# Prologue rework of a fused attention and FFN kernel: earlier input loads, an unrolled DMA queue, setup work moved from Pool to Vector, and filler matmuls on the tensor engine

A Trainium2 kernel in raw Bass, reviewed for correctness before it was run.

## The reference

~~~python
import numpy as np
import jax
import jax.numpy as jnp
def _softmax(x, axis=-1):
    return jax.nn.softmax(x, axis=axis)
def _gelu(x):
    return jax.nn.gelu(x, approximate=True)
def _silu(x):
    return jax.nn.silu(x)
def _sigmoid(x):
    return jax.nn.sigmoid(x)
def _layernorm(x, axis=-1, eps=1e-05):
    m = jnp.mean(x, axis=axis, keepdims=True)
    v = jnp.var(x, axis=axis, keepdims=True)
    return (x - m) / jnp.sqrt(v + eps)
def _scatter_add(tgt, idx, src, axis=0):
    return tgt.at[idx].add(src)
def _segment_sum(src, seg, n):
    return jax.ops.segment_sum(src, seg, n)
kernel_name = 'mk_seq_postln_d1_jaxref_r8_f6368e'
def setup_inputs(seed: int=0):
    np.random.seed(seed)
    _w = jnp.asarray
    def _L0_attn_setup():
        import jax, jax.numpy as jnp
        import numpy as np
        N_HEAD = 16
        N_EMBD = 128
        key = jax.random.key(seed)
        k1, k2 = jax.random.split(key)
        x = jax.random.normal(k1, (2, 256, N_EMBD), dtype=jnp.float32)
        w_qkv = jax.random.normal(k2, (N_EMBD, 3 * N_EMBD), dtype=jnp.float32) * N_EMBD ** (-0.5)
        return {'x': x, 'w_qkv': w_qkv}
    _L0_attn_in = _L0_attn_setup()
    def _L0_ffn_setup():
        import jax, jax.numpy as jnp
        import numpy as np
        DIM = 128
        HIDDEN = 384
        SCALE = 1.0 / 127.0
        def _dequant(w_int, dtype):
            return w_int.astype(dtype) * jnp.asarray(SCALE, dtype)
        key = jax.random.key(seed)
        k_x, k_g, k_u, k_d = jax.random.split(key, 4)
        x = jax.random.normal(k_x, (4, 256, DIM), dtype=jnp.float32)
        w_gate = jax.random.randint(k_g, (HIDDEN, DIM), -127, 128, dtype=jnp.int32)
        w_up = jax.random.randint(k_u, (HIDDEN, DIM), -127, 128, dtype=jnp.int32)
        w_down = jax.random.randint(k_d, (DIM, HIDDEN), -127, 128, dtype=jnp.int32)
        return {'x': x, 'w_gate': w_gate, 'w_up': w_up, 'w_down': w_down}
    _L0_ffn_in = _L0_ffn_setup()
    _d = {'L0_attn_x': _L0_attn_in['x'], 'L0_attn_w_qkv': _L0_attn_in['w_qkv'], 'L0_ffn_w_gate': _L0_ffn_in['w_gate'], 'L0_ffn_w_up': _L0_ffn_in['w_up'], 'L0_ffn_w_down': _L0_ffn_in['w_down']}
    _x0 = _d['L0_attn_x']
    _d['L0_attn_x'] = jax.random.normal(jax.random.fold_in(jax.random.key(seed), 1), (8, 512, 128), dtype=_x0.dtype)
    del _x0
    return _d
def reference(L0_attn_x, L0_attn_w_qkv, L0_ffn_w_gate, L0_ffn_w_up, L0_ffn_w_down):
    def _L0_attn_ref(x, w_qkv):
        import jax, jax.numpy as jnp
        import numpy as np
        N_HEAD = 16
        N_EMBD = 128
        B, T, C = x.shape
        H = N_HEAD
        D = C // H
        qkv = x @ w_qkv
        q, k, v = jnp.split(qkv, 3, axis=2)
        q = q.reshape(B, T, H, D).transpose(0, 2, 1, 3)
        k = k.reshape(B, T, H, D).transpose(0, 2, 1, 3)
        v = v.reshape(B, T, H, D).transpose(0, 2, 1, 3)
        att = jnp.einsum('bhtd,bhsd->bhts', q, k) / np.sqrt(D).astype(np.float32)
        causal = jnp.tril(jnp.ones((T, T), dtype=bool))
        att = jnp.where(causal, att, -jnp.inf)
        att = jax.nn.softmax(att, axis=-1)
        out = jnp.einsum('bhts,bhsd->bhtd', att, v)
        return out.transpose(0, 2, 1, 3).reshape(B, T, C)
    def _L0_ffn_ref(x, w_gate, w_up, w_down):
        import jax, jax.numpy as jnp
        import numpy as np
        DIM = 128
        HIDDEN = 384
        SCALE = 1.0 / 127.0
        def _dequant(w_int, dtype):
            return w_int.astype(dtype) * jnp.asarray(SCALE, dtype)
        wg = _dequant(w_gate, x.dtype)
        wu = _dequant(w_up, x.dtype)
        wd = _dequant(w_down, x.dtype)
        gate = jnp.einsum('bsd,hd->bsh', x, wg)
        up = jnp.einsum('bsd,hd->bsh', x, wu)
        h = jax.nn.silu(gate) * up
        return jnp.einsum('bsh,dh->bsd', h, wd)
    x = L0_attn_x
    x = _layernorm(x + _L0_attn_ref(x, L0_attn_w_qkv), axis=-1)
    x = _layernorm(x + _L0_ffn_ref(x, L0_ffn_w_gate, L0_ffn_w_up, L0_ffn_w_down), axis=-1)
    return x
_drawn_inputs = setup_inputs
def setup_inputs(seed=0):
    import zlib
    import numpy as np
    out = dict(_drawn_inputs(seed))
    spreads = {}
    factors = {}
    for name, (base, spread) in spreads.items():
        noise = np.random.default_rng([zlib.crc32(name.encode()), seed]).standard_normal(out[name].shape)
        drawn = base * np.exp(spread * noise) if base else spread * noise
        out[name] = jnp.asarray(drawn.astype(out[name].dtype))
    for name, factor in factors.items():
        out[name] = (out[name] * factor).astype(out[name].dtype)
    return out
~~~

## The kernel before

This version passed the check below.

Parts that the change does not touch are left out, as marked.

~~~python
from contextlib import ExitStack
import concourse.bass as bass
from concourse import mybir
F32 = mybir.dt.float32
F32R = mybir.dt.float32r
BF16 = mybir.dt.bfloat16
I32 = mybir.dt.int32
ALU = mybir.AluOpType
ACT = mybir.ActivationFunctionType
AX = mybir.AxisListType
P = 128
B, T, C = 8, 512, 128
H, D = 16, 8
HID = 384
NB = T // P
HG = 4
NG = H // HG
GROUPS = B * NG
SLOTS = 5
UNITS = 2 * SLOTS
TERMS = 4
KD = TERMS * D
KM = KD + 1
KS = KD + 3
MX = 10
LAG = 2
VW = 32
MASKED = -3.0e38
SM_SCALE = 1.0 / float(D) ** 0.5
W_SCALE = 1.0 / 127.0
EPS = 1e-5
HC = HID // P
SCR = 16 * 4
LOADED = 16 * 4
NM_LOADED = 16 * 2
def key_block_place(hh, j):
    return ((hh, 0), (HG + hh, 0), (2 * HG + hh % 2, 256 * (hh // 2)), (HG + hh, 384))[j]
def max_blocks(k):
    if k < HG:
        return [(k, 3, 0)]
    if k < 2 * HG:
        return [(k - HG, 2, 0), (k - HG, 0, 384)]
    return [(k - 2 * HG, 1, 0), (k - 2 * HG + 2, 1, 256)]
MX_PLACE = (0, 1, 2, 3, 6, 7, 8, 9, 10, 11)
NM_PLACE = 4
OT_PLACE = 5
def attention_ffn(nc, x, w_qkv, w_gate, w_up, w_down, out):
    ctx = ExitStack()
    with ctx:
        def sb(name, shape, dt):
            return ctx.enter_context(nc.sbuf_tensor(name, shape, dt))
        def sem(name):
            return ctx.enter_context(nc.semaphore(name))
        psum = ctx.enter_context(nc.psum_tensor("psum", [P, 8, 512], F32))
        st_ps = [psum[:, 0:2, :], psum[:, 2:4, :]]
        mx_ps = [psum[:, 4, :], psum[:, 5, :], psum[:, 6, :]]
        pv_ps = psum[:, 7, :]
        identf = sb("identf", [P, P], F32)
        tri_f = sb("tri_f", [P, 4, P], F32)
        tri = sb("tri", [P, 4, P], BF16)
        wqkv = sb("wqkv", [P, 3 * C], F32)
        wraw = sb("wraw", [P, 3, HID], I32)
        wdeq = sb("wdeq", [P, 3, HID], F32)
        wT = sb("wT", [P, 3, HID], F32)
        xa = [sb(f"xa{u}", [P, NB, C], F32) for u in range(2)]
        xT = sb("xT", [P, T], F32)
        res = sb("res", [P, B * NB, C], F32)
        parts = sb("parts", [P, 2, 2, T], F32)
        qx = [sb(f"qx{u}", [P, 2 * NG, T], F32) for u in range(2)]
        kx = [sb(f"kx{u}", [P, 2 * NG, T], F32) for u in range(2)]
        vx = [sb(f"vx{u}", [P, NB * H * VW + VW // 2], F32) for u in range(2)]
        nm = [sb(f"nm{u}", [P, HG, 8], F32) for u in range(2)]
        nm_parts = sb("nm_parts", [P, P], F32)
        nm_T = [sb(f"nm_T{u}", [2 * HG * NB, P], F32) for u in range(2)]
        pt = [sb(f"pt{u}", [P, UNITS, 512], F32) for u in range(2)]
        oT = sb("oT", [P, T], F32)
        rsum = sb("rsum", [P, 2 * NB * HG], F32)
        attn = sb("attn", [P, NB, C], F32)
        scr_q = [nc.dram_tensor(f"scr_q{u}", (H * D, TERMS, T), F32, kind="Internal").ap() for u in range(2)]
        scr_k = [nc.dram_tensor(f"scr_k{u}", (H * D, TERMS, T), F32, kind="Internal").ap() for u in range(2)]
        stats = sb("stats", [P, 2, NB, 6], F32)
        mv = sb("mv", [P, 2, NB, 2], F32)
        veps = sb("veps", [P, 2, NB], F32)
        rstd = sb("rstd", [P, 2, NB], F32)
        minus_half = sb("minus_half", [P, NB], F32)
        x1 = [sb(f"x1_{u}", [P, NB, C], F32) for u in range(2)]
        x1T = [sb(f"x1T{u}", [P, T], F32) for u in range(2)]
        sg = [sb(f"sg{u}", [P, T], F32) for u in range(2)]
        hid = sb("hid", [P, HC, T], F32)
        r2 = sb("r2", [P, NB, C], F32)
        yo = [sb(f"yo{u}", [P, NB, C], F32) for u in range(2)]
        x_in = [sem(f"x_in{u}") for u in range(2)]
        res_in = sem("res_in")
        w_in = sem("w_in")
        wff_in = sem("wff_in")
        ident_made = sem("ident_made")
        tri_step = sem("tri_step")
        tri_made = sem("tri_made")
        rows_set = sem("rows_set")
        v_zeroed = sem("v_zeroed")
        v_ones = sem("v_ones")
        small_set = sem("small_set")
        pool_gate = sem("pool_gate")
        dve_gate = sem("dve_gate")
        xt_made = sem("xt_made")
        xt_copied = sem("xt_copied")
        q_made = sem("q_made")
        k_made = sem("k_made")
        v_made = sem("v_made")
        v_copied = sem("v_copied")
        hi_made = sem("hi_made")
# ... lines 112 to 121 left out
        nm_loaded = sem("nm_loaded")
        st_full = sem("st_full")
        exp_done = sem("exp_done")
        diag_done = sem("diag_done")
# ... lines 126 to 151 left out
        rstd2_made = sem("rstd2_made")
        yo_made = sem("yo_made")
        x_v = x.rearrange("b (n p) c -> b p n c", p=P)
        out_v = out.rearrange("b (n p) c -> b p n c", p=P)
        def bodies(eng, body):
            with eng.Fori(0, (B - 2) // 2) as i:
                for u in range(2):
                    body(i, u, True, True)
            body((B - 2) // 2, 0, False, True)
            body((B - 2) // 2, 1, False, False)
        def fills(i, u, n):
            return i + (u + n // NG) // 2 + 1, (u + n // NG) % 2
        def whole_batches(eng, step):
            step(0, 0, True, False)
            with eng.Fori(0, (B - 4) // 2) as i:
                step(2 * i + 1, 1, False, False)
                step(2 * i + 2, 0, False, False)
            step(B - 3, 1, False, False)
            step(B - 2, 0, False, False)
            step(B - 1, 1, False, True)
        block = ctx.enter_context(nc.Block())
        @block.sync
        def _(sp):
            def x_of(b):
                return x_v[bass.ds(b, 1)].rearrange("a p n c -> (a p) n c")
            def write_parts(b, u):
                for n, scr in enumerate((scr_q[u], scr_k[u])):
                    for part, made in enumerate((hi_made, lo_made)):
                        sp.wait_ge(made, 2 * b + n + 1)
                        terms = (scr[:, 2 * part:2 * part + 2, :], scr[:, part::2, :])[n]
                        sp.dma_start(terms, parts[:, n, part, :].unsqueeze(1).to_broadcast([P, 2, T])).then_inc(scr_written, 16)
            def read_rows(b, u, g):
                half, par = g // 2, g % 2
                sp.wait_ge(scr_written, SCR * b + SCR)
                for dst, scr in ((qx[u], scr_q[u]), (kx[u], scr_k[u])):
                    src = scr.rearrange("(a e y d) r t -> a y (d r) e t", a=2, e=2, y=4, d=D)
                    for f in range(2):
                        sp.dma_start(dst[64 * f:64 * f + KD, 2 * g:2 * g + 2, :],
                                     src[half, 2 * f + par]).then_inc(qk_loaded[u][g], 16)
            def load_negmax(m, u, g):
                sp.wait_ge(nm_copied, m + 1)
                for f in range(2):
                    sp.dma_start(qx[u][64 * f + KM:64 * f + KS, 2 * g:2 * g + 2, :]
                                 .rearrange("r e (i q) -> r (e i) q", q=P),
                                 nm_T[g % 2][16 * f:16 * f + 16, :]).then_inc(nm_loaded, 16)
            for u in range(2):
                sp.sem_inc(out_stored[u], 16)
            sp.dma_start(xa[0][:], x_of(0)).then_inc(x_in[0], 16)
            sp.dma_start(wqkv[:], w_qkv).then_inc(w_in, 16)
            sp.dma_start(xa[1][:], x_of(1)).then_inc(x_in[1], 16)
            for n, w in enumerate((w_gate, w_up)):
                sp.dma_start(wraw[:, n, :].rearrange("p (c d) -> p c d", c=HC),
                             w.rearrange("(c p) d -> p c d", p=P)).then_inc(wff_in, 16)
            sp.dma_start(wraw[:, 2, :], w_down).then_inc(wff_in, 16)
            write_parts(0, 0)
            sp.wait_ge(rows_set, 2)
            for g in range(NG):
                read_rows(0, 0, g)
            load_negmax(0, 0, 0)
            load_negmax(1, 0, 1)
            write_parts(1, 1)
            sp.wait_ge(rows_set, 4)
            for g in range(2):
                read_rows(1, 1, g)
            def body(i, u, prep, more):
                b = 2 * i + u
                for n in range(NG):
                    if more or n + 2 < NG:
                        load_negmax(NG * b + n + 2, fills(i, u, n + 2)[1], (n + 2) % NG)
                    if n == 0:
                        if prep:
                            sp.wait_ge(xt_made, b + 1)
                            sp.dma_start(xa[u][:], x_of(b + 2)).then_inc(x_in[u], 16)
                        sp.dma_start(res[:, bass.ds(NB * b, NB), :], x_of(b)).then_inc(res_in, 16)
                        if more:
                            for g in (2, 3):
                                sp.wait_ge(st_full, SLOTS * NG * b)
                                read_rows(b + 1, 1 - u, g)
                    if n == 2 and prep:
                        for g in range(NG):
                            sp.wait_ge(qk_loaded[u][g], LOADED * fills(i, u, 0)[0])
                        write_parts(b + 2, u)
                    if n == 3 and prep:
                        sp.wait_ge(st_full, SLOTS * NG * b + SLOTS * 2)
                        for g in range(2):
                            read_rows(b + 2, u, g)
            bodies(sp, body)
            with sp.Fori(0, B // 2) as i:
                for u in range(2):
                    sp.wait_ge(yo_made, NB * 2 * i + NB * (u + 1))
                    sp.dma_start(out_v[bass.ds(2 * i + u, 1)].rearrange("a p n c -> (a p) n c"),
                                 yo[u][:]).then_inc(out_stored[u], 16)
            for u in range(2):
                sp.wait_ge(out_stored[u], 16 + 16 * (B // 2))
        @block.tensor
        def _(pe):
            turn = [0]
            def next_pair():
                turn[0] += 1
                return st_ps[(turn[0] - 1) % 2]
            def transposes4(dst, src):
                for n in range(NB):
                    last = pe.transpose(dst[:, P * n:P * n + P], src[:, P * n:P * n + P], identf[:])
                return last
            def turn_x(b, i, u, dst):
                pe.wait_ge(x_in[u], 16 * i + 16)
                transposes4(dst, xa[u][:].rearrange("p n c -> p (n c)")).then_inc(xt_made, 1)
            def project_qk(b, pair):
                pe.wait_ge(xt_copied, b + 1)
                for n in range(2):
                    pe.matmul(pair[:, n, :], wqkv[:, C * n:C * n + C], xT[:],
                              start=True, stop=True).then_inc((q_made, k_made)[n], 1)
            def project_v(b, dst):
                pe.wait_ge(xt_copied, b + 1)
                for n in range(NB):
                    last = pe.matmul(dst[:, C * n:C * n + C], xT[:, P * n:P * n + P], wqkv[:, 2 * C:3 * C],
                                     start=True, stop=True)
                last.then_inc(v_made, 1)
            def turn_negmax(m):
# ... lines 271 to 275 left out
            def scores(u, g, s):
                pair = next_pair()
                for bank in (2 * s, 2 * s + 1):
                    blocks = [(hh, j) for hh in range(HG) for j in range(NB) if key_block_place(hh, j)[0] == bank]
                    for n, (hh, j) in enumerate(blocks):
                        col, width, at = key_block_place(hh, j)[1], T - P * j, 64 * (hh % 2)
                        last = pe.matmul(pair[:, bank % 2, col:col + width],
                                         kx[u][at:at + KS, 2 * g + hh // 2, P * j:P * j + P].bitcast(F32R),
                                         qx[u][at:at + KS, 2 * g + hh // 2, P * j:T].bitcast(F32R),
                                         start=(n == 0), stop=(n == len(blocks) - 1), skip_group_check=True)
                last.then_inc(st_full, 1)
            def maxima(u, g, k):
                bank, at = mx_ps[MX_PLACE[k] % 3], 64 * (k % 2)
                blocks = max_blocks(k)
                for n, (hh, i, col) in enumerate(blocks):
                    width = P * (i + 1)
                    pe.matmul(bank[:, col:col + width],
                              qx[u][at:at + KM, 2 * g + hh // 2, P * i:P * i + P].bitcast(F32R),
                              kx[u][at:at + KM, 2 * g + hh // 2, 0:width].bitcast(F32R),
                              start=(n == 0), stop=False, skip_group_check=True)
                diag = [(col + P * i) // P for _, i, col in blocks]
                diagonal = bank.rearrange("p (m c) -> p m c", c=P)[:, diag[0]:NB:max(1, diag[-1] - diag[0]), :]
                for part in range(2):
                    dst = diagonal[:, :, 64 * part:64 * part + 64]
                    mask = tri[at:at + 64, 2 + part, 0:64 * len(diag)].rearrange("p (m c) -> p m c", c=64)
                    last = pe.matmul(dst, tri[at:at + 64, part, :], mask, start=False, stop=(part == 1),
                                     skip_group_check=True)
                last.then_inc(mx_full, 1)
            def values(G, u, g, j):
                half, par = g // 2, g % 2
                pe.wait_ge(diag_done, NB * G + (1, 2, 4, 3)[j])
                for hh in range(HG):
                    bank, col = key_block_place(hh, j)
                    at = (j * H + 8 * half + 2 * hh + par) * VW + (VW // 2) * (1 - par)
                    last = pe.matmul(pv_ps[VW * hh:VW * hh + VW, P * j:T], vx[u][:, at:at + VW],
                                     pt[g % 2][:, bank, col:col + T - P * j], start=(j == 0 and par == 0),
                                     stop=(j == NB - 1 and par == 1), skip_group_check=True)
                if j == NB - 1:
                    last.then_inc(pv_done, 1)
            def group(G, S=None, M=None, NM=None, PV=None, X=None, OT=None):
                for s in range(SLOTS):
                    if S is not None:
                        u, g, freed = S
                        if s == 0:
                            pe.wait_ge(nm_loaded, NM_LOADED * G + NM_LOADED)
                            for sem_, value in freed:
                                pe.wait_ge(sem_, value)
                        elif s == SLOTS - 1 and X is not None:
                            pe.wait_ge(exp_done, SLOTS * G + SLOTS - 1)
                        elif not (isinstance(G, int) and G == 0 and s == 1):
                            pe.wait_ge(exp_done, SLOTS * G + s - 1)
                        else:
                            pe.wait_ge(wff_copied, 3)
                        scores(u, g, s)
                    if M is not None:
                        m, um, gm, filled = M
                        if s == 0:
                            pe.wait_ge(qk_loaded[um][gm], LOADED * filled)
                        for k in (2 * s, 2 * s + 1):
                            if not (isinstance(m, int) and m == 0 and k < 3):
                                if k == 5 and NM is not None:
                                    pe.wait_ge(nm_copied, NM + 1)
                                elif k == 6 and OT is not None:
                                    pe.wait_ge(attn_made, OT + 2)
                                elif k != 5:
                                    pe.wait_ge(mx_reduced, MX * m + (-2, -1, 0, 1, 4, 0, 3, 5, 6, 7)[k])
                            maxima(um, gm, k)
                    if s == 1 and NM is not None:
                        pe.wait_ge(mx_reduced, MX * M[0] + 2 if M is not None else MX * GROUPS)
                        turn_negmax(NM)
                    if s == 2 and OT is not None:
                        pe.wait_ge(mx_reduced, MX * M[0] + 3 if M is not None else MX * GROUPS)
                        turn_out(OT)
                    if PV is not None and s in (1, 2, 4):
                        b, u, n = PV
                        if s == 1:
                            pe.wait_ge(exp_done, SLOTS * (G - 1) + SLOTS)
                            if n == 0:
                                pe.wait_ge(v_copied, b + 1)
                            if n % 2 == 0:
                                pe.wait_ge(ot_copied, 2 * b + n // 2 + 1)
                        for j in {1: (0,), 2: (1,), 4: (2, 3)}[s]:
                            values(G - 1, u, n, j)
                    if s == 3 and X is not None:
                        pe.wait_ge(exp_done, SLOTS * G + 3)
                        X(next_pair())
            pe.wait_ge(ident_made, 1)
            pair = next_pair()
            turn_x(0, 0, 0, pair[:, 0, :])
            pe.wait_ge(w_in, 16)
            project_qk(0, next_pair())
            pair = next_pair()
            project_v(0, pair[:, 0, :])
            turn_x(1, 0, 1, pair[:, 1, :])
            pe.wait_ge(rows_set, 2)
            pe.wait_ge(tri_made, 4)
            group(-2, M=(0, 0, 0, 1))
            pe.wait_ge(wff_deq, 3)
            pe.wait_ge(lo_made, 2)
            pair = next_pair()
            for n in range(3):
                if n == 2:
                    pe.wait_ge(v_copied, 1)
                    pe.wait_ge(xt_copied, 2)
                    pair = next_pair()
                for c in range(HC):
                    last = pe.transpose(pair[:, n % 2, P * c:P * c + P], wdeq[:, n, P * c:P * c + P], identf[:])
                last.then_inc(wff_turned, 1)
            group(-1, M=(1, 0, 1, 1), NM=0)
            def take_qk(pair):
                project_qk(1, pair)
            group(0, S=(0, 0, [(wff_copied, 2)]), M=(2, 0, 2, 1), NM=1, X=take_qk)
            pe.wait_ge(rows_set, 4)
            def body(i, u, prep, more):
                b = 2 * i + u
                def take_v_x(pair):
                    project_v(b + 1, pair[:, 0, :])
                    if prep:
                        turn_x(b + 2, i + 1, u, pair[:, 1, :])
                for n in range(NG):
                    G = NG * b + n + 1
                    S = M = X = None
                    if more or n + 1 < NG:
                        freed = [(exp_done, SLOTS * G - 1)]
                        if n == 0 and more:
                            freed = freed + [(lo_made, 2 * b + 4)]
                        if n == 1 and more:
                            freed = [(v_copied, b + 2)] + ([(xt_copied, b + 3)] if prep else [])
                        if n == 2 and prep:
                            freed = [(lo_made, 2 * b + 6)]
                        S = (fills(i, u, n + 1)[1], (n + 1) % NG, freed)
                    if more or n + 1 + LAG < NG:
                        filled, um = fills(i, u, n + 1 + LAG)
                        M = (G + LAG, um, (n + 1 + LAG) % NG, filled)
                    if n == 0 and more:
                        X = take_v_x
                    if n == 1 and prep:
                        def X(pair):
                            project_qk(b + 2, pair)
                    group(G, S, M, G + 1 if more or n + 2 < NG else None, (b, u, n), X,
                          None if n % 2 else 2 * b + n // 2 - 1)
            bodies(pe, body)
            pe.wait_ge(attn_made, 2 * B)
# ... lines 419 to 424 left out
            def ffn(c, u, first, last_one):
                pe.wait_ge(x1t_copied, c + 1)
                for m in range(HC):
# ... lines 428 to 431 left out
                    pe.matmul(psum[:, 1 + k % 2, :], wT[:, 0, P * m:P * m + P], x1T[u][:],
                              start=True, stop=True).then_inc(gate_full, 1)
                    pe.matmul(psum[:, 3 + k % 2, :], wT[:, 1, P * m:P * m + P], x1T[u][:],
                              start=True, stop=True).then_inc(up_full, 1)
                if not last_one:
                    turn_x1(c + 1, 1 - u)
# ... lines 438 to 449 left out
        def _(act):
# ... lines 451 to 455 left out
            def copy_xt(b, src):
                act.wait_ge(xt_made, b + 1)
                if not (isinstance(b, int) and b == 0):
                    act.wait_ge(k_made, b)
# ... lines 460 to 467 left out
            def copy_v(b, u, src):
                act.wait_ge(v_made, b + 1)
                if not (isinstance(b, int) and b < 2):
                    act.wait_ge(pv_done, NG * b - NG)
                v_at = vx[u][:, 0:NB * H * VW].rearrange("p (n h w) -> p n h w", n=NB, h=H)
                act.activation(v_at[:, :, :, VW // 2:VW // 2 + D], src.rearrange("p (n h d) -> p n h d", n=NB, h=H),
                               copy).then_inc(v_copied, 1)
            def exp_slot(G, g, s):
                act.wait_ge(st_full, SLOTS * G + s + 1)
                if s == 0 and not (isinstance(G, int) and G < 2):
                    act.wait_ge(pv_done, G - 1)
# ... lines 479 to 481 left out
                act.wait_ge(nm_turned, m + 1)
                if not (isinstance(m, int) and m < 2):
                    act.wait_ge(nm_loaded, NM_LOADED * (m - 1))
                act.activation(nm_T[g % 2][:], mx_ps[NM_PLACE % 3][0:2 * HG * NB, 0:P], copy).then_inc(nm_copied, 1)
            def copy_out(hf):
                act.wait_ge(pv_done, 2 * hf + 2)
                act.wait_ge(o_turned, hf + 1)
                act.activation(oT[:], pv_ps, copy).then_inc(ot_copied, 1)
            copy_xt(0, next_pair()[:, 0, :])
            first_parts(0, next_pair())
            pair = next_pair()
            copy_xt(1, pair[:, 1, :])
            act.wait_ge(v_ones, 2)
            copy_v(0, 0, pair[:, 0, :])
            pair = next_pair()
            for n in range(3):
                if n == 2:
                    pair = next_pair()
                act.wait_ge(wff_turned, n + 1)
                act.activation(wT[:, n, :], pair[:, n % 2, 0:HID], copy).then_inc(wff_copied, 1)
            copy_negmax(0, 0)
            for s in range(SLOTS):
                exp_slot(0, 0, s)
                if s == 1:
                    copy_negmax(1, 1)
                if s == 3:
                    first_parts(1, next_pair())
            def body(i, u, prep, more):
                b = 2 * i + u
                for n in range(NG):
                    G = NG * b + n + 1
                    for s in range(SLOTS):
                        if more or n + 1 < NG:
                            exp_slot(G, (n + 1) % NG, s)
                        if s == 1 and (more or n + 2 < NG):
                            copy_negmax(G + 1, n)
                        if s == 3:
                            if n == 0 and more:
                                pair = next_pair()
                                copy_v(b + 1, 1 - u, pair[:, 0, :])
                                if prep:
                                    copy_xt(b + 2, pair[:, 1, :])
                            if n == 1 and prep:
# ... lines 525 to 545 left out
        def _(dve):
            turn = [0]
            def low_parts(b, pair):
                for n in range(2):
                    dve.wait_ge(hi_made, 2 * b + n + 1)
                    dve.tensor_tensor(parts[:, n, 1, :].bitcast(F32R), pair[:, n, :], parts[:, n, 0, :],
                                      ALU.subtract).then_inc(lo_made, 1)
            def reduce_group(M, g, after_k5=None, after_k7=None):
                best = nm[g % 2]
                for k in range(MX):
                    if k == 6 and after_k5 is not None:
                        after_k5()
                    if k == 8 and after_k7 is not None:
                        after_k7()
                    if k == 0 and not (isinstance(M, int) and M < 2):
# ... lines 561 to 567 left out
                    else:
                        dst = best[:, k - 2 * HG::2, 4]
                        src = bank.rearrange("p (e c) -> p e c", e=2)
                    dve.tensor_reduce(dst, src, AX.X, ALU.max, negate=True).then_inc(mx_reduced, 1)
                dve.wait_ge(mx_reduced, MX * M + 2 * HG)
                dve.tensor_reduce(best[:, :, 5], best[:, :, 0:3], AX.X, ALU.min).then_inc(nm_made, 1)
            def normalise(hf, half, b):
                dve.wait_ge(o_turned, hf + 2)
                turned = mx_ps[OT_PLACE % 3]
                dve.reciprocal(rsum[:], turned.rearrange("p (r w) -> p r w", w=VW // 2)[:, :, D]).then_inc(rs_made, 1)
                if half == 0:
                    dve.wait_ge(res_made, b + 1)
                dve.wait_ge(rs_made, hf + 2)
                dve.tensor_tensor(attn[:, :, 64 * half:64 * half + 64].rearrange("p n (r d) -> p n r d", d=D),
                                  turned.rearrange("p (n r w) -> p n r w", n=NB, w=VW // 2)[:, :, :, 0:D],
                                  rsum[:].rearrange("p (n r) -> p n r", n=NB).unsqueeze(3)
                                  .to_broadcast([P, NB, 2 * HG, D]), ALU.mult).then_inc(attn_made, 1)
            dve.memset(qx[0][:], 0.0).then_inc(rows_set, 1)
            dve.memset(oT[:], 1.0).then_inc(ot_copied, 1)
            low_parts(0, st_ps[1])
            reduce_group(0, 0)
            reduce_group(1, 1)
            reduce_group(2, 2, after_k7=lambda: low_parts(1, st_ps[1]))
            turn[0] = 6 + SLOTS
            def body(i, u, prep, more):
                b = 2 * i + u
                for n in range(NG):
                    G = NG * b + n + 1
                    last = not more and n + 1 == NG
                    def normalise_half():
                        normalise(2 * b + n // 2 - 1, (n // 2 + 1) % 2, b)
                    def next_low_parts():
                        low_parts(b + 2, st_ps[turn[0] % 2])
                    turn[0] += SLOTS - 1
                    if more or n + 1 + LAG < NG:
                        reduce_group(G + LAG, (n + 1 + LAG) % NG, None if n % 2 else normalise_half,
                                     next_low_parts if n == 1 and prep else None)
                    elif n % 2 == 0:
                        normalise_half()
                    turn[0] += 1
                    if n == 0 and more or n == 1 and prep:
                        turn[0] += 1
            bodies(dve, body)
            def norm_stats(src, k, st_made, mv_made, count):
                for n in range(NB):
# ... lines 613 to 624 left out
            def norm1(c, u):
# ... lines 626 to 629 left out
                for n in range(NB):
                    dve.tensor_scalar(x1[u][:, n, :], res[:, bass.ds(NB * c + n, 1), :].rearrange("p a c -> p (a c)"),
                                      mv[:, 0, n, 0:1], rstd[:, 0, n:n + 1], ALU.subtract, ALU.mult).then_inc(x1_made, 1)
            def ffn(c, u, first, last_one):
                for m in range(HC):
# ... lines 635 to 637 left out
                    if not first and m == 0:
                        dve.wait_ge(y_full, c)
                    dve.tensor_tensor(hid[:, m, :], psum[:, 3 + k % 2, :], sg[k % 2][:], ALU.mult).then_inc(hid_made, 1)
                    if m == 0 and not last_one:
                        norm1(c + 1, 1 - u)
# ... lines 643 to 645 left out
                if not first:
                    dve.wait_ge(yo_made, NB * c)
                dve.tensor_tensor(r2[:].rearrange("p n c -> p (n c)"), psum[:, 5, :],
                                  x1[u][:].rearrange("p n c -> p (n c)"), ALU.add).then_inc(r2_made, 1)
                dve.wait_ge(r2_made, c + 1)
                norm_stats(lambda n: r2[:, n, :], 1, st2_made, mv2_made, NB * c + NB)
# ... lines 652 to 657 left out
        def _(pool):
# ... lines 659 to 664 left out
            pool.wait_ge(ident_made, 1)
            pool.memset(kx[0][:], 1.0).then_inc(rows_set, 1)
            pool.wait_ge(small_set, 2)
            pool.wait_ge(rows_set, 2)
            n = 0
            for f in range(2):
# ... lines 671 to 683 left out
                row = half[:, 1, 0:64]
                pool.affine_select(out=row, in_=row, pattern=[[0, 64]], compare_op=ALU.not_equal,
                                   fill=1.0, base=-63, channel_multiplier=1).then_inc(tri_step, 1)
                last = half[:, 1, 64:P]
                pool.affine_select(out=last, in_=last, pattern=[[1, 64]], compare_op=ALU.not_equal,
                                   fill=0.0, base=-126, channel_multiplier=1).then_inc(tri_step, 1)
                n += 3
            pool.wait_ge(tri_step, n)
            for part in range(4):
                pool.tensor_scalar(tri[:, part, :], tri_f[:, part, :], 1.0, 0.0, ALU.mult, ALU.add).then_inc(tri_made, 1)
            pool.memset(minus_half[:], -0.5).then_inc(small_set, 1)
            pool.memset(nm_parts[:], 0.0).then_inc(small_set, 1)
            for u in range(2):
                pool.memset(vx[u][:], 0.0).then_inc(v_zeroed, 1)
                pool.wait_ge(v_zeroed, u + 1)
                pool.memset(vx[u][:, 0:NB * H * VW].rearrange("p (s w) -> p s w", w=VW)[:, :, VW // 2 + D:VW // 2 + D + 1],
                            1.0).then_inc(v_ones, 1)
            pool.wait_ge(wff_in, 48)
            for n in range(3):
                pool.tensor_scalar(wdeq[:, n, :], wraw[:, n, :], W_SCALE, 0.0, ALU.mult, ALU.add).then_inc(wff_deq, 1)
            pool.wait_ge(wff_deq, 3)
            pool.memset(qx[1][:], 0.0).then_inc(rows_set, 1)
            pool.memset(kx[1][:], 1.0).then_inc(rows_set, 1)
            pool.wait_ge(rows_set, 4)
            pool.wait_ge(small_set, 4)
            def split_negmax(M, g):
                def rows(part):
                    return nm_parts[:, 0:32].rearrange("p (f r e i) -> p e f r i", f=2, r=2, e=2)[:, :, :, part, :]
                best = nm[g % 2][:, :, 3:7].rearrange("p (e f) i -> p e f i", e=2)
                pool.wait_ge(nm_made, M + 1)
                pool.wait_ge(mx_reduced, MX * M + MX)
                if not (isinstance(M, int) and M == 0):
                    pool.wait_ge(nm_turned, M)
                pool.sem_inc(pool_gate, 1)
                pool.tensor_scalar(rows(0).bitcast(F32R), best, 1.0, 0.0, ALU.mult, ALU.add).then_inc(nm_hi, 1)
                pool.wait_ge(nm_hi, M + 1)
                pool.tensor_tensor(rows(1), best, rows(0), ALU.subtract).then_inc(nm_split, 1)
            def clear_diagonal(G, g, s):
                for j in {1: (0,), 3: (1, 3), 4: (2,)}[s]:
                    bank, col = key_block_place(0, j)
                    step = 256 if j == 2 else 512
                    blocks = (pt[g % 2][:].rearrange("p b q -> p (b q)")[:, 512 * bank:512 * bank + HG * step]
                              .rearrange("p (h q) -> p h q", h=HG)[:, :, col:col + P])
                    pool.wait_ge(exp_done, SLOTS * G + s + 1)
                    pool.sem_inc(pool_gate, 1)
                    pool.affine_select(out=blocks, in_=blocks, pattern=[[0, HG], [1, P]], compare_op=ALU.is_ge,
                                       fill=0.0, base=0, channel_multiplier=-1).then_inc(diag_done, 1)
            def add_attention(b):
                pool.wait_ge(res_in, 16 * b + 16)
                pool.wait_ge(attn_made, 2 * b + 3)
                x_b = res[:, bass.ds(NB * b, NB), :]
                pool.tensor_tensor(x_b, x_b, attn[:], ALU.add).then_inc(res_made, 1)
            split_negmax(0, 0)
            split_negmax(1, 1)
# ... lines 738 to 740 left out
            def body(i, u, prep, more):
                b = 2 * i + u
                for n in range(NG):
                    G = NG * b + n + 1
# ... lines 745 to 752 left out
            def inverse_deviation(c, k, mv_made, ve_made, rstd_made):
                pool.wait_ge(mv_made, NB * c + NB)
                pool.sem_inc(pool_gate, 1)
                pool.tensor_scalar(veps[:, k, :], mv[:, k, :, 1], 1.0, EPS, ALU.mult, ALU.add).then_inc(ve_made, 1)
                pool.wait_ge(ve_made, c + 1)
                pool.tensor_tensor(rstd[:, k, :], veps[:, k, :], minus_half[:], ALU.pow).then_inc(rstd_made, 1)
            def norm2(c, u):
                pool.wait_ge(rstd2_made, c + 1)
                if not (isinstance(c, int) and c < 2):
                    pool.wait_ge(out_stored[u], 8 * (c - u) + 16)
                pool.sem_inc(pool_gate, 1)
                for n in range(NB):
                    pool.tensor_scalar(yo[u][:, n, :], r2[:, n, :], mv[:, 1, n, 0:1], rstd[:, 1, n:n + 1],
                                       ALU.subtract, ALU.mult).then_inc(yo_made, 1)
            def ffn(c, u, first, last_one):
                if not (last_one or isinstance(c, int) and c == B - 2):
# ... lines 769 to 775 left out
_INS = ["L0_attn_x", "L0_attn_w_qkv", "L0_ffn_w_gate", "L0_ffn_w_up", "L0_ffn_w_down"]
def kernel(**inputs):
# ... lines 778 to 782 left out
    for name in _INS:
        a = np.ascontiguousarray(inputs[name])
        arrays[name] = a
        args.append(nc.dram_tensor(name, a.shape, mybir.dt.from_np(a.dtype), kind="ExternalInput").ap())
    out = nc.dram_tensor("out", (B, T, C), F32, kind="ExternalOutput").ap()
# ... lines 788 to 790 left out
~~~

## The change

The change shortens the start-up of the kernel. The DMA program is unrolled in Python, and each `x` tile is fetched two batches further ahead. Clearing `vx` and dequantising the FFN weights move from Pool to the vector engine, and the FFN weight transposes come before the first row-maximum groups. Matmuls on a zero tile, written to the still unused value bank, keep the tensor engine active while it waits in the prologue.

~~~diff
--- before.py
+++ after.py
@@ -69,8 +69,9 @@
         qx = [sb(f"qx{u}", [P, 2 * NG, T], F32) for u in range(2)]
         kx = [sb(f"kx{u}", [P, 2 * NG, T], F32) for u in range(2)]
         vx = [sb(f"vx{u}", [P, NB * H * VW + VW // 2], F32) for u in range(2)]
         nm = [sb(f"nm{u}", [P, HG, 8], F32) for u in range(2)]
+        zeros = sb("zeros", [P, T], BF16)
         nm_parts = sb("nm_parts", [P, P], F32)
         nm_T = [sb(f"nm_T{u}", [2 * HG * NB, P], F32) for u in range(2)]
         pt = [sb(f"pt{u}", [P, UNITS, 512], F32) for u in range(2)]
         oT = sb("oT", [P, T], F32)
@@ -95,8 +96,9 @@
         wff_in = sem("wff_in")
         ident_made = sem("ident_made")
         tri_step = sem("tri_step")
         tri_made = sem("tri_made")
+        zeros_set = sem("zeros_set")
         rows_set = sem("rows_set")
         v_zeroed = sem("v_zeroed")
         v_ones = sem("v_ones")
         small_set = sem("small_set")
@@ -172,9 +174,9 @@
         block = ctx.enter_context(nc.Block())
         @block.sync
         def _(sp):
             def x_of(b):
-                return x_v[bass.ds(b, 1)].rearrange("a p n c -> (a p) n c")
+                return x_v[b]
             def write_parts(b, u):
                 for n, scr in enumerate((scr_q[u], scr_k[u])):
                     for part, made in enumerate((hi_made, lo_made)):
                         sp.wait_ge(made, 2 * b + n + 1)
@@ -206,42 +208,44 @@
             write_parts(0, 0)
             sp.wait_ge(rows_set, 2)
             for g in range(NG):
                 read_rows(0, 0, g)
+            for b in (2, 3):
+                sp.wait_ge(xt_made, b - 1)
+                sp.dma_start(xa[b % 2][:], x_of(b)).then_inc(x_in[b % 2], 16)
             load_negmax(0, 0, 0)
             load_negmax(1, 0, 1)
             write_parts(1, 1)
             sp.wait_ge(rows_set, 4)
             for g in range(2):
                 read_rows(1, 1, g)
-            def body(i, u, prep, more):
-                b = 2 * i + u
+            for b in range(B):
+                i, u = b // 2, b % 2
+                prep, more = b + 2 < B, b + 1 < B
                 for n in range(NG):
                     if more or n + 2 < NG:
                         load_negmax(NG * b + n + 2, fills(i, u, n + 2)[1], (n + 2) % NG)
                     if n == 0:
-                        if prep:
-                            sp.wait_ge(xt_made, b + 1)
-                            sp.dma_start(xa[u][:], x_of(b + 2)).then_inc(x_in[u], 16)
-                        sp.dma_start(res[:, bass.ds(NB * b, NB), :], x_of(b)).then_inc(res_in, 16)
                         if more:
                             for g in (2, 3):
-                                sp.wait_ge(st_full, SLOTS * NG * b)
+                                if b > 0:
+                                    sp.wait_ge(st_full, SLOTS * NG * b)
                                 read_rows(b + 1, 1 - u, g)
+                        sp.dma_start(res[:, NB * b:NB * b + NB, :], x_of(b)).then_inc(res_in, 16)
+                    if n == 1 and b + 4 < B:
+                        sp.wait_ge(xt_made, b + 3)
+                        sp.dma_start(xa[u][:], x_of(b + 4)).then_inc(x_in[u], 16)
                     if n == 2 and prep:
                         for g in range(NG):
                             sp.wait_ge(qk_loaded[u][g], LOADED * fills(i, u, 0)[0])
                         write_parts(b + 2, u)
                     if n == 3 and prep:
                         sp.wait_ge(st_full, SLOTS * NG * b + SLOTS * 2)
                         for g in range(2):
                             read_rows(b + 2, u, g)
-            bodies(sp, body)
-            with sp.Fori(0, B // 2) as i:
-                for u in range(2):
-                    sp.wait_ge(yo_made, NB * 2 * i + NB * (u + 1))
-                    sp.dma_start(out_v[bass.ds(2 * i + u, 1)].rearrange("a p n c -> (a p) n c"),
-                                 yo[u][:]).then_inc(out_stored[u], 16)
+            for b in range(B):
+                sp.wait_ge(yo_made, NB * b + NB)
+                sp.dma_start(out_v[b], yo[b % 2][:]).then_inc(out_stored[b % 2], 16)
             for u in range(2):
                 sp.wait_ge(out_stored[u], 16 + 16 * (B // 2))
         @block.tensor
         def _(pe):
@@ -311,9 +315,12 @@
                                      pt[g % 2][:, bank, col:col + T - P * j], start=(j == 0 and par == 0),
                                      stop=(j == NB - 1 and par == 1), skip_group_check=True)
                 if j == NB - 1:
                     last.then_inc(pv_done, 1)
-            def group(G, S=None, M=None, NM=None, PV=None, X=None, OT=None):
+            def keep_busy(n):
+                for _ in range(n):
+                    pe.matmul(pv_ps, zeros[:, 0:P], zeros[:], start=True, stop=True, skip_group_check=True)
+            def group(G, S=None, M=None, NM=None, PV=None, X=None, OT=None, busy=0):
                 for s in range(SLOTS):
                     if S is not None:
                         u, g, freed = S
                         if s == 0:
@@ -355,8 +362,10 @@
                             if n % 2 == 0:
                                 pe.wait_ge(ot_copied, 2 * b + n // 2 + 1)
                         for j in {1: (0,), 2: (1,), 4: (2, 3)}[s]:
                             values(G - 1, u, n, j)
+                    if busy:
+                        keep_busy(busy)
                     if s == 3 and X is not None:
                         pe.wait_ge(exp_done, SLOTS * G + 3)
                         X(next_pair())
             pe.wait_ge(ident_made, 1)
@@ -366,11 +375,8 @@
             project_qk(0, next_pair())
             pair = next_pair()
             project_v(0, pair[:, 0, :])
             turn_x(1, 0, 1, pair[:, 1, :])
-            pe.wait_ge(rows_set, 2)
-            pe.wait_ge(tri_made, 4)
-            group(-2, M=(0, 0, 0, 1))
             pe.wait_ge(wff_deq, 3)
             pe.wait_ge(lo_made, 2)
             pair = next_pair()
             for n in range(3):
@@ -380,12 +386,17 @@
                     pair = next_pair()
                 for c in range(HC):
                     last = pe.transpose(pair[:, n % 2, P * c:P * c + P], wdeq[:, n, P * c:P * c + P], identf[:])
                 last.then_inc(wff_turned, 1)
-            group(-1, M=(1, 0, 1, 1), NM=0)
+            pe.wait_ge(zeros_set, 1)
+            keep_busy(8)
+            pe.wait_ge(rows_set, 2)
+            pe.wait_ge(tri_made, 4)
+            group(-2, M=(0, 0, 0, 1), busy=3)
+            group(-1, M=(1, 0, 1, 1), NM=0, busy=3)
             def take_qk(pair):
                 project_qk(1, pair)
-            group(0, S=(0, 0, [(wff_copied, 2)]), M=(2, 0, 2, 1), NM=1, X=take_qk)
+            group(0, S=(0, 0, [(wff_copied, 2)]), M=(2, 0, 2, 1), NM=1, X=take_qk, busy=1)
             pe.wait_ge(rows_set, 4)
             def body(i, u, prep, more):
                 b = 2 * i + u
                 def take_v_x(pair):
@@ -490,9 +501,9 @@
             copy_xt(0, next_pair()[:, 0, :])
             first_parts(0, next_pair())
             pair = next_pair()
             copy_xt(1, pair[:, 1, :])
-            act.wait_ge(v_ones, 2)
+            act.wait_ge(v_ones, 1)
             copy_v(0, 0, pair[:, 0, :])
             pair = next_pair()
             for n in range(3):
                 if n == 2:
@@ -581,11 +592,22 @@
                 dve.tensor_tensor(attn[:, :, 64 * half:64 * half + 64].rearrange("p n (r d) -> p n r d", d=D),
                                   turned.rearrange("p (n r w) -> p n r w", n=NB, w=VW // 2)[:, :, :, 0:D],
                                   rsum[:].rearrange("p (n r) -> p n r", n=NB).unsqueeze(3)
                                   .to_broadcast([P, NB, 2 * HG, D]), ALU.mult).then_inc(attn_made, 1)
+            def clear_v(u):
+                dve.memset(vx[u][:], 0.0).then_inc(v_zeroed, 1)
+                dve.wait_ge(v_zeroed, u + 1)
+                dve.memset(vx[u][:, 0:NB * H * VW].rearrange("p (s w) -> p s w", w=VW)[:, :, VW // 2 + D:VW // 2 + D + 1],
+                           1.0).then_inc(v_ones, 1)
+            dve.memset(zeros[:], 0.0).then_inc(zeros_set, 1)
             dve.memset(qx[0][:], 0.0).then_inc(rows_set, 1)
             dve.memset(oT[:], 1.0).then_inc(ot_copied, 1)
+            clear_v(0)
             low_parts(0, st_ps[1])
+            dve.wait_ge(wff_in, 48)
+            for n in range(3):
+                dve.tensor_scalar(wdeq[:, n, :], wraw[:, n, :], W_SCALE, 0.0, ALU.mult, ALU.add).then_inc(wff_deq, 1)
+            clear_v(1)
             reduce_group(0, 0)
             reduce_group(1, 1)
             reduce_group(2, 2, after_k7=lambda: low_parts(1, st_ps[1]))
             turn[0] = 6 + SLOTS
@@ -692,17 +714,8 @@
             for part in range(4):
                 pool.tensor_scalar(tri[:, part, :], tri_f[:, part, :], 1.0, 0.0, ALU.mult, ALU.add).then_inc(tri_made, 1)
             pool.memset(minus_half[:], -0.5).then_inc(small_set, 1)
             pool.memset(nm_parts[:], 0.0).then_inc(small_set, 1)
-            for u in range(2):
-                pool.memset(vx[u][:], 0.0).then_inc(v_zeroed, 1)
-                pool.wait_ge(v_zeroed, u + 1)
-                pool.memset(vx[u][:, 0:NB * H * VW].rearrange("p (s w) -> p s w", w=VW)[:, :, VW // 2 + D:VW // 2 + D + 1],
-                            1.0).then_inc(v_ones, 1)
-            pool.wait_ge(wff_in, 48)
-            for n in range(3):
-                pool.tensor_scalar(wdeq[:, n, :], wraw[:, n, :], W_SCALE, 0.0, ALU.mult, ALU.add).then_inc(wff_deq, 1)
-            pool.wait_ge(wff_deq, 3)
             pool.memset(qx[1][:], 0.0).then_inc(rows_set, 1)
             pool.memset(kx[1][:], 1.0).then_inc(rows_set, 1)
             pool.wait_ge(rows_set, 4)
             pool.wait_ge(small_set, 4)
~~~

## The check

The check is the build for the chip, then a run in the instruction-level simulator with its race detector on. The run must end, and the outputs must be finite and agree with the reference within bounds. The ways it can end:

A. it passes
B. a data race: two accesses to the same memory (SBUF, PSUM or DRAM) that nothing orders, a PSUM bank conflict among them
C. a semaphore race: a wait that different increments can meet, or an increment or clear that is not ordered with a wait and can change what the wait sees
D. deadlock or hang: instructions wait on each other for ever, whether the build finds the cycle, the simulator stops, or the run times out
E. NaN or inf turns up in an output or on the way
F. wrong values: finite, but they differ from the reference by more than the check allows
G. a read of memory that was never written or still holds another tile's data, or an access out of bounds
H. the build refuses the kernel: no space, an operand or instruction that the hardware rules do not allow, or a check of the builder such as low-precision accumulation
I. the chip stops the program with an error

## The review, before the run

**Value bank.** `keep_busy` writes `pv_ps`, bank 7, only in the prologue and in groups -2, -1 and 0. Pairs use banks 0–3 and maxima use banks 4–6. The first real user is `values` in group 1, on the same engine. Its `start=(j == 0 and par == 0)` clears all four quadrants, one per `hh`, over columns 0:512. The only reader, `copy_out`, waits for `pv_done` 2. `zeros` is filled by the first DVE instruction, and PE waits for `zeros_set` 1. Both operands are bf16, K=128, N=512, one bank. Safe.

**Pair order.** Groups -2 and -1 take no pair, so moving the weight transposes ahead of them leaves the turns unchanged: 0 x0, 1 qk0, 2 v0 and x1, 3 and 4 weights, 5 the first score. Turn 3 reuses banks 2–3 after `lo_made` 2. Turn 4 reuses banks 0–1 after `v_copied` 1 and `xt_copied` 2. Scores still wait for `wff_copied` 2, then 3.

**Deadlock in the prologue.**
- DVE runs `clear_v(0)`, `low_parts(0)`, `wff_in` 48, dequantisation, `clear_v(1)`, then the reductions.
- `hi_made` needs only copy_xt(0) and project_qk(0).
- The `wff_in` DMAs are issued before SP blocks in `write_parts(0, 0)`.
- PE's `wff_deq` 3 therefore arrives, ACT's `v_ones` 1 precedes `low_parts`, and ACT reaches `copy_negmax(0, 0)` after transposes that PE now issues earlier. No cycle.

**x tiles.** Loads 2 and 3 wait for `xt_made` 1 and 2. Load b+4 waits for `xt_made` b+3, meaning `turn_x(b+2)` has finished reading that slot. That turn runs in group 4b+1. SP reaches the wait after `nm_copied` 4b+4, which comes from group 4b+2, so it cannot block. Each `x_in[u]` totals 4×16 = 64, and PE's last wait is 16·3+16 = 64. Each refill is issued after PE's previous wait on that semaphore.

**Rest of SP.** Dropping the b=0 wait removes a wait for 0. `res_in` has the same increments. The `res` load moves behind two `read_rows`, whose `st_full` and `scr_written` conditions are already met there, so its relation to `add_attention` is as before. `out_stored` reaches 16+64 = 80, matching the final wait.

**rows_set.** Pool waits for 2 before incrementing to 3 and 4, so a wait for 2 still means `qx[0]` and `kx[0]`. Earlier memsets of `qx[1]` and `kx[1]` meet no other access before `rows_set` 4.

**Least trust: `act.wait_ge(v_ones, 1)`.** Nothing waits for `v_ones` 2 any more, and `copy_v(1, 1)` waits only for `v_made` 2.
- The zero fill of `vx[1]` is closed by DVE's own `dve.wait_ge(v_zeroed, u + 1)`. Later `mx_reduced` increments carry it to PE, whose `project_v(1)` in group 1 raises `v_made`.
- The ones memset writes column 24 of each 32-wide slot, and `copy_v` writes 16:24, so those two do not overlap.
- PE's `values` reads column 24. It is ordered because PE has waited on `mx_reduced` values raised by DVE instructions behind that memset.
- This needs in-order completion on DVE across different semaphores. Existing waits already need ordered completion: `mx_reduced` 8 is awaited with ten reductions issued. PE also signals whole groups from the last matmul. A detector that refuses this edge would report a data race here.

**Space and types.** The visible SBUF tensors sum to about 204,600 bytes per partition with the extra 1 KiB. The Trainium skill's SBUF page gives about 208 KiB usable (212,992 bytes). One more semaphore is harmless. The int32 to fp32 scaling on DVE is the same arithmetic, exact at |w| ≤ 127 before scaling. `x_v[b]` and `out_v[b]` have the same p, n, c shape as the old slices.

**Numerics.** No value that reaches the output changes.

Chances: A 82, B 8, C 3, D 2, E 1, F 1, G 1, H 2, I 0.

Forecast: A.

## The result

The version failed with a semaphore race.

~~~text
SemaphoreRace: SP (I-440) increments semaphore 102:res_in from 112 to 128 and is not ordered after Pool (I-5024)'s wait for it >= 112, which can be met by SP (I-427) (incremented it to 112) and also by this update: on hardware the wait may pass after either.
~~~

## The repair

A later version passed the same check. Against the failing version:

~~~diff
--- before.py
+++ after.py
@@ -224,18 +224,20 @@
                 for n in range(NG):
                     if more or n + 2 < NG:
                         load_negmax(NG * b + n + 2, fills(i, u, n + 2)[1], (n + 2) % NG)
                     if n == 0:
                         if more:
                             for g in (2, 3):
                                 if b > 0:
                                     sp.wait_ge(st_full, SLOTS * NG * b)
                                 read_rows(b + 1, 1 - u, g)
+                    if n == 1:
+                        sp.wait_ge(res_made, b + 1)
                         sp.dma_start(res[:, NB * b:NB * b + NB, :], x_of(b)).then_inc(res_in, 16)
                     if n == 1 and b + 4 < B:
                         sp.wait_ge(xt_made, b + 3)
                         sp.dma_start(xa[u][:], x_of(b + 4)).then_inc(x_in[u], 16)
                     if n == 2 and prep:
                         for g in range(NG):
                             sp.wait_ge(qk_loaded[u][g], LOADED * fills(i, u, 0)[0])
                         write_parts(b + 2, u)
                     if n == 3 and prep:
@@ -504,18 +506,19 @@
             copy_xt(1, pair[:, 1, :])
             act.wait_ge(v_ones, 1)
             copy_v(0, 0, pair[:, 0, :])
             pair = next_pair()
             for n in range(3):
                 if n == 2:
                     pair = next_pair()
                 act.wait_ge(wff_turned, n + 1)
                 act.activation(wT[:, n, :], pair[:, n % 2, 0:HID], copy).then_inc(wff_copied, 1)
+            act.wait_ge(v_ones, 2)
             copy_negmax(0, 0)
             for s in range(SLOTS):
                 exp_slot(0, 0, s)
                 if s == 1:
                     copy_negmax(1, 1)
                 if s == 3:
                     first_parts(1, next_pair())
             def body(i, u, prep, more):
                 b = 2 * i + u
~~~

## Which parts matter

Each of these was run through the same check:

- only the part of the repair at lines 233 to 233 (from `sp.dma_start(res[:, NB * b:NB * b + NB, :], x_of(b)).then_inc(res_in, `) of the failing version: passed the check
- only the part of the repair at lines 513 to 513 (from `copy_negmax(0, 0)`) of the failing version: failed with a semaphore race, as before

## Why

**The fault.** All eight `res` loads count on one semaphore, `res_in`, 16 each. Pool's `add_attention(b)` waits with `pool.wait_ge(res_in, 16 * b + 16)`. That wait proves load b landed only if load b+1 is not issued before load b has landed or Pool has passed the wait. In the failing version nothing on SP ensures this for loads 6 and 7.

**The message, counted out.** The rise from 112 to 128 is the eighth load, b = 7. The wait for 112 is `add_attention(6)`. From the b = 6 load SP goes through `load_negmax` for 27, 28, 29 and 30, each one wait and two DMAs. That is twelve instructions, then the next `res` load, and 427 + 13 = 440. So only four `nm_copied` waits separate the two loads, the last for 31.

**Why `nm_copied` 31 does not help.**
- The copy for 31 follows `turn_negmax(30)`, which PE issues at `s == 1` of group 29.
- After its `res_in` wait, `add_attention(6)` waits for `attn_made` 15. Only then does it run the add that raises `res_made`. Until that rise it shows other engines nothing.
- `attn_made` 15 is raised by `normalise(13, ...)`, which runs at `k == 6` of `reduce_group(31)` and waits for `o_turned` 15. PE issues `turn_out(13)` at `s == 2` of group 29, after `turn_negmax(30)`.

What SP has seen is therefore earlier than anything Pool can show after its wait. Load 7 may raise `res_in` while Pool still waits for 112, and increments of either load can meet that wait. This is the tool's statement.

**What the repair does.** `sp.wait_ge(res_made, b + 1)` stands directly before the `res` load. At b = 0, the half-0 `normalise` needs `res_made` 1, yet `add_attention(0)` needs a later `attn_made`. One rise must therefore come from a line left out, or the earlier version would hang. With that rise, b + 1 means `add_attention(b - 1)` is finished, its `res_in` wait included. At most one load is then uncollected.

This cures the fault rather than silencing the check. It does not wait on its own load: of the `res` loads, `add_attention(b - 1)` needs only those already issued. It also needs `attn_made` 2b+1, and the repaired version ran to its end. Moving the load to `n == 1` places the new wait after the row-maximum load of that trip. Whether the wait would also do at `n == 0` is not run.

The other part, `act.wait_ge(v_ones, 2)`, has nothing to do with this failure. Alone it failed as before, and the `res_made` part alone passed.

**What is not settled.** By the same count, no shown wait orders load b after `add_attention(b - 1)` for any b from 1 to 7, yet the message shown names only the last pair. The version before the change has the same four `nm_copied` waits before its b = 7 load, besides two `read_rows` whose conditions are older, and it passed. So the change most likely brought in the fault through the moved load, which the two `read_rows` no longer follow. No run shown tests the move alone, and how the checker decides which pairs to report is not shown.

## On a chip

It could do harm. The Trainium skill's page on DMA says that when two DMAs in flight share a semaphore, early completions of the later one can fill the count for the earlier, and it reports stale data seen on trn2. Here Pool could add attention to rows of `res` that load 6 had not yet filled, though load 6 would have to lag through the roughly four groups of work between the two loads, and no chip run is shown.

## The review in hindsight

The miss is in the paragraph on the rest of SP: "`res_in` has the same increments" and "so its relation to `add_attention` is as before". The second statement is not true in code, since the two `read_rows` no longer follow the load, and it does not show that the load was ordered.

The review had the right test in hand. For the input tiles it wrote "Each refill is issued after PE's previous wait on that semaphore", and it did not put that question to `res_in`. `add_attention` shows that Pool posts only `res_made` after its wait, and no line of SP's program waits for `res_made`. The wait before the load that reaches furthest into the group sequence, `nm_copied` 4b+3, comes from `s == 1` of the group whose `s == 2` leads to `attn_made` 2b+1. Those visible lines show the missing order. A semaphore race received 3 of 100.

The place named least trusted, `v_ones`, was closed correctly: the version without the second `v_ones` wait passed once the `res` load was ordered.

## What to carry to other kernels

For every semaphore that several DMAs raise in turn and on which a consumer waits for less than the total, find the line that keeps the DMAs beyond the count waited for from being issued before the counted ones have landed or the consumer has passed its wait for them. Matching totals do not supply that order. When a change moves or unrolls a DMA queue, put this question to each such semaphore again, including those whose relation looks unchanged, since a pass of the earlier version does not prove the order in the new one. Here a wait on the consumer's own completion semaphore, placed before the next load, supplied it; check that the value waited for can be reached only after the consumer has passed its wait for the load before.
